# A change to a kernel

A Trainium2 kernel in raw Bass. Each change is traced through the code before it is run; then its result is given, and at the end why.

## The inputs

The reference program's inputs, by name, type and shape:

~~~text
L0_attn_x: float32 [8, 2048, 256]
L0_attn_Wqkv: float32 [256, 768]
L0_attn_bqkv: float32 [768]
L0_attn_Wg: float32 [256, 682]
L0_attn_bg: float32 [682]
L0_attn_Wu: float32 [256, 682]
L0_attn_bu: float32 [682]
L0_attn_Wd: float32 [682, 256]
L0_attn_bd: float32 [256]
L0_attn_g1: float32 [256]
L0_attn_b1: float32 [256]
L0_attn_g2: float32 [256]
L0_attn_b2: float32 [256]
L0_ffn_weight: float32 [256, 256]
~~~

## The kernel

This version passes the check below. Parts that the changes do not touch are left out, as marked.

~~~python
from contextlib import ExitStack
import concourse.bass as bass
from concourse import mybir
P = 128
D = 256
DC = D // P
H = 682
HF = H // P
HT = H - HF * P
HC = HF + 1
UT = 64
MAIN = 32
REM = HT - MAIN
TH = MAIN + 3 * REM
BIAS = UT + TH
BATCH, SEQ = 8, 2048
TOK = 512
TILES = TOK // P
PAIRS = TILES // 2
GROUPS = BATCH * SEQ // TOK
GPB = SEQ // TOK
LEAD = GPB + 1
# ... lines 23 to 28 left out
HRING = 3
KP = 2
KU = 2
SG = 3
RZ = 3
# ... lines 34 to 37 left out
XT = LEAD
TURNED = LEAD
BLOCK = 32
def steps(text):
    return [(name, int(n)) for name, n in (step.split() for step in text.split(","))]
def fill(text):
# ... lines 44 to 68 stand in the diff
    zT_high 0, zT_high 1, silu_gate 0, h_high 0, silu_gate 1, last_rows 0, h_high 1, silu_gate 2,
    h_high 2, last_rows 1, last_rows 2, silu_gate 3, silu_gate 4, h_high 3, last_rows 3, h_high 4,
    silu_gate 5, h_high 5""")
END_VECTOR = steps("""
    zT_low 0, ffn_rows 0, zT_low 1, ffn_rows 1, last_stats 0, h_rows 0, last_shift 0, h_low 0, h_rows 1,
    h_low 1, h_rows 2, h_rows 3, h_low 2, h_low 3, h_rows 4, h_low 4, h_rows 5, h_low 5""")
END_GPSIMD = steps("""
    z_g1 0, end_terms 0, last_rstd 0, last_gain 0, z_g1 1, z_g1 2, last_offset 0, z_g1 3, last_gate 0,
    last_gain 1, last_add 0, last_gain 2, last_offset 1, last_gate 1, last_add 1, last_offset 2,
    last_gain 3, last_gate 2, last_add 2, last_offset 3, tail_again 0, tail_again 1, last_gate 3,
    last_add 3""")
DRAIN_VECTOR = steps("""
    ffn_rows 0, ffn_rows 1, last_stats 0, end_rows 0""")
FILL_JOBS = fill("""
    warm 9 0, warm 9 1, warm 9 2, TX 0 0, TX 0 1, K 0 0, K 0 1, warm 0 0, warm 0 1, XK 0 0, TX 1 0,
    XK 0 1, TX 1 1, XK 0 2, XK 0 3, K 1 0, K 1 1, warm 1 0, setup_bias_0 0 0, warm 1 1,
# ... lines 85 to 101 stand in the diff
    a_stats 2 0, k_add 1 0, setup_d_bias 0 0, k_add 1 1, k_max 1 0, a_norm 2 0, k_max 1 1, xT_low 2 0,
# ... lines 103 to 117 stand in the diff
    a, q, f = i + LEAD, i + 1, i
    if i < 0:
        return FILL_JOBS
    jobs = []
    for kind, n in order_of(i, FILL_JOBS, TENSOR_JOBS, END_JOBS):
        g = {"K": a, "XK": a, "TX": a + 1, "G": f, "U": f, "GU": f, "D": f - 1 if n >= LATE_D else f}.get(kind, q)
        if 0 <= g < GROUPS and (kind != "KV" or q % GPB == 0) and (kind, g, n) not in FILL_JOBS:
            jobs.append((kind, g, n))
# ... lines 126 to 129 left out
ITERATIONS = range(-1, GROUPS + 1)
SETUP_JOBS = ("setup_bias_0", "setup_bias_1", "setup_bias_2", "setup_sum", "setup_transposes")
OWN_BANK = ("D", "XK")
# ... lines 133 to 136 left out
def build_kernel(nc, x, wqkv, bqkv, wg, bg, wu, bu, wd, bd, g1, b1, g2, b2, wt, out):
# ... lines 138 to 144 left out
    with ctx:
        def sb(name, shape, dt=f32):
            return ctx.enter_context(nc.sbuf_tensor(name, shape, dt))
        def sem(name):
            return ctx.enter_context(nc.semaphore(name))
# ... lines 150 to 179 left out
        xn = sb("xn", [P, TILES, D])
# ... lines 181 to 189 left out
        kp = sb("kp", [P, KP, 2, D])
# ... lines 191 to 197 left out
        qp = sb("qp", [P, DC, TOK])
        qp_h = sb("qp_h", [P, DC, TOK], f32r)
        qp_l = sb("qp_l", [P, DC, TOK], f32r)
# ... lines 201 to 203 left out
        rz = sb("rz", [P, RZ, TILES, D])
        zT_h = sb("zT_h", [P, DC, TOK], f32r)
        zT_l = sb("zT_l", [P, DC, TOK], f32r)
        sg = sb("sg", [P, SG, TILES, D])
        hs = sb("hs", [P, 2, TOK])
        h_h = sb("h_h", [P, HRING, TOK], f32r)
        h_l = sb("h_l", [P, HRING, TOK], f32r)
        ht = sb("ht", [P, TOK], f32r)
# ... lines 212 to 216 left out
        s_w = {n: sem("s_load_" + n) for n in ("qk", "t", "bk", "gu", "d", "v")}
        s_clear = sem("s_clear")
        s_mask = sem("s_mask")
        s_vec = sem("s_vec")
        s_b1w = sem("s_b1w")
        s_hb1 = sem("s_hb1")
        s_xa = [sem(f"s_xa{n}") for n in range(2)]
        s_xq = [sem(f"s_xq{n}") for n in range(3)]
        s_out = [sem(f"s_out{n}") for n in range(RZ)]
# ... lines 226 to 235 stand in the diff
        def parts3(hi_l, lo_l, hi_r, lo_r):
            return ((hi_l, hi_r), (lo_l, hi_r), (hi_l, lo_r))
        def job_bank(kind, g, n):
            return bank[NUMBER[kind, g, n] % RING]
        def hidden(g, c):
            return job_bank("U", g, c) if c < HF else hs[:, (HC * g + c) % 2, :]
        def normed(g):
            return xq[:, 0, :, :] if g < PLAIN and g % 2 else xn[:, :, :]
# ... lines 244 to 249 stand in the diff
            return len(range(TURNED + (g - TURNED) % 2, g + 1, 2))
        def freed(kind, g, n):
# ... lines 252 to 258 stand in the diff
            }[kind]
# ... lines 260 to 265 stand in the diff
        raw_qk = qp
        raw_t = hs
        rz_row = rz[:, :, :, :].rearrange("p a t d -> p (a t d)")
        raw_all = rz_row[:, 0:DC * NGU].rearrange("p (c n) -> p c n", c=DC)
        raw_gu, raw_tail = raw_all[:, :, 0:2 * HF * P], raw_all[:, :, 2 * HF * P:NGU]
        raw_d = sg[:, :, :, :].rearrange("p a t d -> p (a t) d")
        def run_steps(order, table):
            done = () if table["at"] < 0 else FILLED
            for name, *at in order:
# ... lines 275 to 277 left out
                elif 0 <= g < GROUPS and (name, g, at[-1]) not in done:
                    step(g, at[-1])
        @block.sync
        def _(eng):
            def load_xa(g):
                if g - 2 >= TURNED:
                    eng.wait_ge(S["xTl"], PAIRS * (g - 1))
                elif g >= 2:
                    eng.wait_ge(S["xn"], TILES * (g - 1))
# ... lines 287 to 291 left out
            def turn_out(g):
                eng.wait_ge(S["tn"], g - TURNED + 1)
                if g - 2 >= TURNED:
                    eng.wait_ge(s_land[g % 2], 16 * turns(g - 2))
                blocks = turned[g % 2].rearrange("(j r) (q n) -> q r j n", r=BLOCK, n=P)
                for q_ in range(P // BLOCK):
                    part = xa[q_ * BLOCK:(q_ + 1) * BLOCK, g % 2, :, :].rearrange("p t d -> p (t d)")
                    eng.dma_start(blocks[q_], part.rearrange("p (j n) -> p j n", n=P)).then_inc(s_turned[g % 2], 16)
            def turn_in(g):
# ... lines 301 to 306 stand in the diff
            eng.dma_start(raw_qk[:, :, :], rows(wqkv[:, 0:2 * D])).then_inc(s_w["qk"], 16)
            eng.dma_start(bk1b[:, :], row(bqkv[D:2 * D]).to_broadcast([P, D])).then_inc(s_w["bk"], 16)
            load_xa(1)
            eng.dma_start(raw_t[:, :, 0:D], rows(wt)).then_inc(s_w["t"], 16)
            eng.wait_ge(s_clear, 3)
            for dst, v in ((bvb[:, :], bqkv[2 * D:3 * D]), (g1b[:, :], g1), (g2b[:, :], g2), (b2b[:, :], b2)):
                eng.dma_start(dst, row(v).to_broadcast([P, D])).then_inc(s_vec, 16)
            with nc.allow_non_contiguous_dma(reason="a few vectors as columns"):
                for dst, v in ((bq[:, :], bqkv[0:D]), (g1c[:, :], g1), (b1c[:, :], b1)):
                    eng.dma_start(dst, v.rearrange("(c p) -> p c", p=P)).then_inc(s_vec, 16)
# ... lines 317 to 342 left out
            for i in ITERATIONS:
                a, q, last = i + LEAD, i + 1, i - 1
                if i == -1:
# ... lines 346 to 348 left out
                    eng.wait_ge(S["XK"], TILES * PLAIN)
# ... lines 350 to 357 left out
                            at = 2 * HF * P + tail
                            eng.dma_start(hb1[0:TH, n * HC + HF:(n + 1) * HC],
                                          b1w[at:at + TH].rearrange("(c p) -> p c", p=TH)).then_inc(s_hb1, 16)
                if a + 2 < GROUPS:
                    load_xa(a + 2)
# ... lines 363 to 371 stand in the diff
            eng.dma_start(out_v[last][:, 0:FIRST_OUT, :], rz[:, last % RZ, 0:FIRST_OUT, :])\
               .then_inc(s_out[last % RZ], 16)
            eng.wait_ge(S["o_last"], TILES)
            eng.dma_start(out_v[last][:, FIRST_OUT:TILES, :], rz[:, last % RZ, FIRST_OUT:TILES, :])\
               .then_inc(s_out_rest, 16)
            for n in range(RZ):
                eng.wait_ge(s_out[n], 16 * len(range(n, GROUPS, RZ)))
            eng.wait_ge(s_out_rest, 16)
        @block.gpsimd
        def _(eng):
# ... lines 382 to 393 left out
            for n, (mask, tests, rows_) in enumerate((
                    (less_w, ((ALU.is_ge, BIAS - REM, 1), (ALU.not_equal, BIAS, 1)), slice(MAIN, UT)),
                    (less_h, ((ALU.is_ge, BIAS - 2 * REM, 1), (ALU.is_ge, BIAS - REM - 1, -1)), slice(UT, UT + MAIN)))):
# ... lines 397 to 406 left out
            def rstd(k, g, dst):
# ... lines 408 to 417 left out
            def xn_low(g, p):
                if g < PLAIN:
                    return
                eng.wait_ge(S["xh"], PAIRS * (g - PLAIN) + p + 1)
                if g > PLAIN:
                    eng.wait_ge(S["XK"], TILES * g)
                t = slice(2 * p, 2 * p + 2)
                eng.tensor_tensor(xn_l[:, t, :], xn[:, t, :], xn_h[:, t, :].bitcast(f32),
                                  ALU.subtract).then_inc(S["xl"], 1)
            def sum_k(g, t):
                n, slot = TILES * g + t, (g // GPB) % 2
                part = kp[:, (n // 2) % KP, t % 2, :]
                eng.wait_ge(S["kp"], n // 2 + 1)
                if g % GPB == 0 and t == 0:
                    if g >= 2 * GPB:
                        eng.wait_ge(S["KV"], DC * (g // GPB - 1))
                    eng.tensor_copy(ksum[:, slot, :], part).then_inc(S["ks"], 1)
                else:
                    eng.wait_ge(S["ks"], n)
                    eng.tensor_tensor(ksum[:, slot, :], ksum[:, slot, :], part, ALU.add).then_inc(S["ks"], 1)
            def each_tile(v):
                return v[:, :].unsqueeze(1).to_broadcast([P, TILES, D])
            def last_gain(g, t):
                if g < GROUPS - 1:
                    row_ = rz[:, g % RZ, t, :]
                    eng.wait_ge(S["n2"], TILES * g + t + 1)
                    eng.tensor_tensor(row_, row_, g2b[:, :], ALU.mult).then_inc(S["a"], 1)
            def last_offset(g, t):
                if g < GROUPS - 1:
                    row_ = rz[:, g % RZ, t, :]
                    eng.wait_ge(S["a"], TILES * g + t + 1)
                    eng.tensor_tensor(row_, row_, b2b[:, :], ALU.add).then_inc(S["b"], 1)
            def last_gate(g, t):
                if g < GROUPS - 1:
                    row_ = rz[:, g % RZ, t, :]
                    eng.wait_ge(S["b"], TILES * g + t + 1)
                    eng.wait_ge(S["sg"], PAIRS * g + t // 2 + 1)
                    eng.tensor_tensor(row_, row_, sg[:, g % SG, t, :], ALU.mult).then_inc(S["c"], 1)
            def last_add(g, t):
                if g < GROUPS - 1:
                    row_ = rz[:, g % RZ, t, :]
                    eng.wait_ge(S["c"], TILES * g + t + 1)
                    eng.tensor_tensor(row_, row_, xq[:, g % 3, t, :], ALU.add).then_inc(S["o"], 1)
            def end_terms(g, _):
                spare = rz[:, (g + 1) % RZ, :, :]
                eng.wait_ge(S["sg"], PAIRS * (g + 1))
                eng.wait_ge(s_out[(g + 1) % RZ], 16 * ((g + 1) // RZ))
                eng.tensor_tensor(spare, sg[:, g % SG, :, :], each_tile(b2b), ALU.mult).then_inc(S["bs"], 1)
                eng.wait_ge(S["bs"], 1)
                eng.tensor_tensor(sg[:, g % SG, :, :], sg[:, g % SG, :, :], each_tile(g2b), ALU.mult)\
                   .then_inc(S["gs"], 1)
# ... lines 469 to 475 stand in the diff
            def tail_again(g, n):
                eng.wait_ge(S["h"], HC * (g + 1))
                if g:
                    eng.wait_ge(S["D"], HC * g)
                if n:
# ... lines 481 to 484 left out
            def setup_d_low():
                eng.wait_ge(S["w_dh"], 1)
                eng.tensor_tensor(wd_l[:, 0:HF, :], raw_d[:, 0:HF, :], wd_h[:, 0:HF, :].bitcast(f32),
                                  ALU.subtract).then_inc(S["w_dl"], 1)
            for i in ITERATIONS:
                a, q, f, last = i + LEAD, i + 1, i, i - 1
                run_steps(order_of(i, FILL_GPSIMD, GPSIMD_STEPS, END_GPSIMD), {
                    "at": i,                    "xn_low": (a, xn_low), "sum_k": (a, sum_k), "z_g1": (f, z_g1), "tail_again": (f, tail_again), "last_gain": (last, last_gain), "last_offset": (last, last_offset),
                    "last_gate": (last, last_gate), "last_add": (last, last_add),
                    "end_terms": (f, end_terms),
                    "a_rstd": (a + 1, lambda g, _: rstd(0, g, rstd0[:, g % LN0, :])),
                    "q_rstd": (q, lambda g, _: rstd(1, g, rstd1[:, :])),
                    "last_rstd": (last, lambda g, _: rstd(2, g, rstd2[:, :])), "setup_d_low": (a, setup_d_low)})
        @block.scalar
        def _(eng):
            def act(out_, in_, func, name, **kw):
                return eng.activation(out_, in_, func, **kw).then_inc(S[name], 1)
            def xn_high(g, p):
                t = slice(2 * p, 2 * p + 2)
                if g < PLAIN:
                    return
                eng.wait_ge(S["xn"], TILES * g + 2 * p + 2)
                if g > PLAIN:
                    eng.wait_ge(S["XK"], TILES * g)
                act(xn_h[:, t, :], xn[:, t, :], ACT.Copy, "xh")
            def xT_high(g, p):
                if g < TURNED:
                    eng.wait_ge(S["TX"], PAIRS * g + p + 1)
                    act(xT_h[:, g % XT, :, p * D:(p + 1) * D],
                        job_bank("TX", g, p)[:, :].rearrange("p (c n) -> p c n", c=DC), ACT.Copy, "xTh")
            def x_high(g, c):
                if g >= TURNED:
                    eng.wait_ge(s_land[g % 2], 16 * turns(g))
                    if g >= XT:
                        eng.wait_ge(S["Q"], DC * (g - XT + 1))
                        eng.wait_ge(S["B"], PAIRS * (g - XT + 1))
                    act(in_blocks(xT_h[:, g % XT, c, :]), landed(g, c), ACT.Copy, "xTh")
            def k_exp(g, p):
                n = PAIRS * g + p
                part = ku[:, n % KU, :, :]
                eng.wait_ge(S["k1"], n + 1)
                if n >= KU:
                    eng.wait_ge(S["kp"], n - KU + 1)
                act(part, kp[:, n % KP, :, :], ACT.Relu, "mK", scale=-1.0, bias=ones[:, 0:1])
                eng.wait_ge(S["mK"], n + 1)
                act(part, part, ACT.Exp, "eK", scale=-1.0)
            def k_high(g, p):
                if g < PLAIN:
                    return
                n = PAIRS * g + p
                eng.wait_ge(S["kp"], n + 1)
                if g > PLAIN:
                    eng.wait_ge(S["XK"], TILES * (g - 1) + 2 * p + 2)
                act(kp_h[:, 2 * p:2 * p + 2, :], kp[:, n % KP, :, :], ACT.Copy, "kph")
# ... lines 539 to 545 stand in the diff
                eng.wait_ge(S["mQ"], DC * g + c + 1)
                act(qp[:, c, :], qp[:, c, :], ACT.Exp, "eQ", scale=-1.0)
            def q_high(g, c):
                eng.wait_ge(S["qp"], DC * g + c + 1)
                if g:
                    eng.wait_ge(S["N"], TILES * g)
                act(qp_h[:, c, :], qp[:, c, :], ACT.Copy, "qph")
            def x_res(g, t):
                eng.wait_ge(s_xq[g % 3], 16 * (g // 3 + 1))
                eng.wait_ge(S["nm0"], g + 1)
                if g >= RZ and t == 0:
                    eng.wait_ge(s_out[g % RZ], 16 * (g // RZ))
                act(rz[:, g % RZ, t, :], xq[:, g % 3, t, :], ACT.Identity, "xr",
                    scale=rstd0[:, g % LN0, t:t + 1], bias=nmr0[:, g % LN0, t:t + 1])
            def z_rows(g, t):
                eng.wait_ge(S["nm1"], g + 1)
                act(rz[:, g % RZ, t, :], rz[:, g % RZ, t, :], ACT.Identity, "z",
                    scale=rstd1[:, t:t + 1], bias=nmr1[:, t:t + 1])
            def last_rows(g, t):
                if g < GROUPS - 1:
# ... lines 566 to 577 stand in the diff
                    eng.wait_ge(S["G"], 2 * (HF * g + c) + 1)
                    src = job_bank("G", g, c)
                else:
                    eng.wait_ge(S["GU"], g + 1)
                    src = job_bank("GU", g, c)
# ... lines 583 to 587 left out
                if c == 0 and (g + 1) % GPB == 0 and g + 1 < GROUPS:
                    eng.wait_ge(S["KV"], DC * ((g + 1) // GPB + 1))
                act(hs[0:rows, n % 2, :], src[0:rows, :], ACT.Silu, "S", bias=hb[0:rows, c:c + 1])
            def h_high(g, c):
                n, rows = HC * g + c, P if c < HF else TH
                eng.wait_ge(S["h"], n + 1)
                if c < HF:
# ... lines 595 to 598 left out
                    dst = h_h[:, m % HRING, :]
                else:
                    if g:
                        eng.wait_ge(S["D"], HC * g)
                    dst = ht[UT:UT + rows, :]
                act(dst, hidden(g, c)[0:rows, :], ACT.Copy, "hh")
            def xk_copy(g, _):
                if g % GPB == 0:
                    eng.wait_ge(S["XK"], TILES * (g + GPB))
                    if g == 0:
                        eng.wait_ge(S["w_ternT"], 1)
                    if g:
                        eng.wait_ge(S["KV"], DC * (g // GPB))
                        eng.wait_ge(S["h"], HC * (g - 1))
                    act(xk, xk_bank[:, :].rearrange("p (c n) -> p c n", c=DC), ACT.Copy, "xk")
            def kv_high(g, c):
                if g % GPB == 0:
                    eng.wait_ge(S["kv"], DC * (g // GPB) + c + 1)
                    if g:
                        eng.wait_ge(S["N"], TILES * g)
                    act(kv_h[:, c, :], job_bank("KV", g, c)[:, 0:KVW], ACT.Copy, "kvh")
            def silu_tern(g, p):
                eng.wait_ge(S["B"], PAIRS * g + p + 1)
# ... lines 622 to 649 left out
            for i in ITERATIONS:
                a, q, f, last = i + LEAD, i + 1, i, i - 1
# ... lines 652 to 663 left out
        def _(eng):
# ... lines 665 to 680 left out
            def a_stats(g, _=0):
# ... lines 682 to 685 left out
            def a_norm(g, _=0):
                eng.wait_ge(S["rs0"], g + 1)
                if 2 <= g <= PLAIN:
                    eng.wait_ge(S["XK"], TILES * (g - 1))
                if g > PLAIN:
                    eng.wait_ge(S["xl"], PAIRS * (g - PLAIN))
                    eng.wait_ge(S["TX"], PAIRS * min(g, TURNED))
                if g > TURNED:
                    eng.wait_ge(S["tn"], g - TURNED)
                for t in range(TILES):
                    eng.tensor_scalar(normed(g)[:, t, :], xa[:, g % 2, t, :], mv[:, 0, t, 0:1],
                                      rstd0[:, g % LN0, t:t + 1], ALU.subtract, ALU.mult).then_inc(S["xn"], 1)
                if g >= LN0:
                    eng.wait_ge(S["xr"], TILES * (g - LN0 + 1))
                eng.scalar_tensor_tensor(out=nmr0[:, g % LN0, :], in0=mv[:, 0, :, 0], scalar=-1.0,
                                         in1=rstd0[:, g % LN0, :], op0=ALU.mult, op1=ALU.mult).then_inc(S["nm0"], 1)
            def x_turn(g, _=0):
                if g >= TURNED:
                    eng.wait_ge(S["xn"], TILES * (g + 1))
                    whole = xa[:, g % 2, :, :].rearrange("p t d -> p (t d)")
                    eng.transpose(whole.rearrange("p (j t n) -> p t j n", t=TILES, n=BLOCK),
                                  xn[:, :, :].rearrange("p t (j n) -> p t j n", n=BLOCK)).then_inc(S["tn"], 1)
            def x_low(g, c):
                if g >= TURNED:
                    eng.wait_ge(S["xTh"], DC * g + c + 1)
                    eng.tensor_tensor(in_blocks(xT_l[:, g % XT, c, :]), landed(g, c),
                                      in_blocks(xT_h[:, g % XT, c, :]).bitcast(f32),
                                      ALU.subtract).then_inc(S["xTl"], 1)
            def xT_low(g, p):
                if g >= TURNED:
                    return
                eng.wait_ge(S["xTh"], PAIRS * g + p + 1)
                cols = slice(p * D, (p + 1) * D)
                eng.tensor_tensor(xT_l[:, g % XT, :, cols],
                                  job_bank("TX", g, p)[:, :].rearrange("p (c n) -> p c n", c=DC),
                                  xT_h[:, g % XT, :, cols].bitcast(f32), ALU.subtract).then_inc(S["xTl"], 1)
            def k_add(g, p):
                n = PAIRS * g + p
                eng.wait_ge(S["K"], n + 1)
                if n >= KP:
                    eng.wait_ge(S["ks"], 2 * (n - KP + 1))
                    if n - KP < PAIRS * PLAIN:
                        eng.wait_ge(S["XK"], 2 * (n - KP + 1))
                eng.tensor_tensor(kp[:, n % KP, :, :], job_bank("K", g, p)[:, :].rearrange("p (t n) -> p t n", t=2),
                                  bk1b[:, :].unsqueeze(1).to_broadcast([P, 2, D]), ALU.add).then_inc(S["k1"], 1)
            def k_max(g, p):
                n = PAIRS * g + p
                eng.wait_ge(S["eK"], n + 1)
                eng.tensor_tensor(kp[:, n % KP, :, :], kp[:, n % KP, :, :], ku[:, n % KU, :, :],
                                  ALU.max).then_inc(S["kp"], 1)
            def k_low(g, p):
                if g < PLAIN:
                    return
                n = PAIRS * g + p
                eng.wait_ge(S["kph"], n - PAIRS * PLAIN + 1)
                pair = slice(2 * p, 2 * p + 2)
                eng.tensor_tensor(kp_l[:, pair, :], kp[:, n % KP, :, :], kp_h[:, pair, :].bitcast(f32),
                                  ALU.subtract).then_inc(S["kpl"], 1)
            def q_elu(g, c):
                n = DC * g + c
                eng.wait_ge(S["eQ"], n + 1)
                eng.scalar_tensor_tensor(out=qp[:, c, :], in0=job_bank("Q", g, c)[:, :],
                                         scalar=bq1[:, c:c + 1], in1=qp[:, c, :],
                                         op0=ALU.add, op1=ALU.max).then_inc(S["qp"], 1)
            def q_low(g, c):
                eng.wait_ge(S["qph"], DC * g + c + 1)
                eng.tensor_tensor(qp_l[:, c, :], qp[:, c, :], qp_h[:, c, :].bitcast(f32),
                                  ALU.subtract).then_inc(S["qpl"], 1)
            def attn(g, t):
                n, num = TILES * g + t, job_bank("N", g, t)
                eng.wait_ge(S["N"], n + 1)
# ... lines 757 to 762 left out
                eng.scalar_tensor_tensor(out=rz[:, g % RZ, t, :], in0=num[:, 0:D],
                                         scalar=den[:, n % 2, 1:2], in1=rz[:, g % RZ, t, :],
                                         op0=ALU.mult, op1=ALU.add).then_inc(S["r"], 1)
                eng.wait_ge(S["r"], n + 1)
                stats(1, g, t, rz[:, g % RZ, t, :])
            def attn_norm(g, _=0):
                eng.wait_ge(S["rs1"], g + 1)
                if g:
# ... lines 771 to 782 stand in the diff
                    eng.wait_ge(S["G"], 2 * (HF * g + c + 1))
                    up = job_bank("U", g, c)[:, :]
                else:
                    up = job_bank("GU", g, c)[UT:UT + TH, :]
                eng.wait_ge(S["S"], n + 1)
                eng.scalar_tensor_tensor(out=hidden(g, c)[0:rows, :], in0=up,
# ... lines 789 to 791 left out
            def h_low(g, c):
                n, rows = HC * g + c, P if c < HF else TH
                eng.wait_ge(S["hh"], n + 1)
                if c < HF:
                    slot = (HF * g + c) % HRING
                    eng.tensor_tensor(h_l[:, slot, :], hidden(g, c)[:, :], h_h[:, slot, :].bitcast(f32),
                                      ALU.subtract).then_inc(S["hl"], 1)
                else:
                    part = ht[UT:UT + TH, :]
                    eng.scalar_tensor_tensor(out=part, in0=part.bitcast(f32), scalar=less_h[UT:UT + TH, 0:1],
                                             in1=hidden(g, c)[0:TH, :], op0=ALU.mult, op1=ALU.add)\
                       .then_inc(S["hl"], 1)
            def ffn_rows(g, p):
                eng.wait_ge(S["D"], HC * (g + 1))
                eng.wait_ge(S["zg"], TILES * g + 2 * p + 2)
                pair = rz[:, g % RZ, 2 * p:2 * p + 2, :]
                eng.tensor_tensor(pair, d_bank[p][:, :].rearrange("p (t n) -> p t n", t=2), pair,
                                  ALU.add).then_inc(S["r2"], 1)
            def last_stats(g, _=0):
                for t in range(TILES):
                    eng.wait_ge(S["r2"], PAIRS * g + t // 2 + 1)
                    stats(2, g, t, rz[:, g % RZ, t, :])
                aggregate(2, g)
            def last_shift(g, _=0):
                if g < GROUPS - 1:
# ... lines 817 to 821 left out
            def end_rows(g, _=0):
                eng.wait_ge(S["ag2"], TILES * (g + 1))
                eng.wait_ge(S["gs"], 1)
                for t in range(TILES):
                    row_ = rz[:, g % RZ, t, :]
                    eng.scalar_tensor_tensor(out=row_, in0=row_, scalar=mv[:, 2, t, 0:1], in1=sg[:, g % SG, t, :],
                                             op0=ALU.subtract, op1=ALU.mult).then_inc(S["a_last"], 1)
# ... lines 829 to 835 left out
            def kv_bias(g, c):
                if g % GPB == 0:
                    eng.wait_ge(S["KV"], DC * (g // GPB) + c + 1)
                    kv = job_bank("KV", g, c)
                    eng.scalar_tensor_tensor(out=kv[:, 0:D], in0=bvb[:, :], scalar=kv[:, D:D + 1],
                                             in1=kv[:, 0:D], op0=ALU.mult, op1=ALU.add).then_inc(S["kv"], 1)
            def kv_low(g, c):
                if g % GPB == 0:
                    eng.wait_ge(S["kvh"], DC * (g // GPB) + c + 1)
                    eng.tensor_tensor(kv_l[:, c, :], job_bank("KV", g, c)[:, 0:KVW],
                                      kv_h[:, c, :].bitcast(f32), ALU.subtract).then_inc(S["kvl"], 1)
# ... lines 847 to 849 left out
            def setup_qk_low(half):
                w = slice(half * D, (half + 1) * D)
                eng.wait_ge(S["w_qkh"], 2 - half)
                eng.tensor_tensor(wqk_l[:, :, w], raw_qk[:, :, w], wqk_h[:, :, w].bitcast(f32),
                                  ALU.subtract).then_inc(S["w_qkl"], 1)
# ... lines 855 to 876 left out
            def setup_hidden_biases():
                eng.wait_ge(s_vec, 16 * VECTORS)
                eng.wait_ge(s_hb1, 16 * 4)
                eng.tensor_tensor(cols(hb)[:, :, 0:HF], cols(hb1)[:, :, 0:HF],
                                  cols(hb0)[:, :, 0:HF], ALU.add).then_inc(S["w_hb"], 1)
                eng.tensor_tensor(cols(hb)[0:TH, :, HF:HC], cols(hb1)[0:TH, :, HF:HC],
                                  cols(hb0)[0:TH, :, HF:HC], ALU.add).then_inc(S["w_hb"], 1)
            def setup_gu_low(c):
                eng.wait_ge(S["w_guh"], c + 1)
                eng.scalar_tensor_tensor(out=wgu_l[:, c, :], in0=raw_all[:, c, :], scalar=g1c[:, c:c + 1],
                                         in1=wgu_h[:, c, :].bitcast(f32), op0=ALU.mult, op1=ALU.subtract)\
                   .then_inc(S["w_gul"], 1)
            def setup_d_bias():
                low = slice(UT + MAIN, P)
# ... lines 891 to 893 left out
            def setup_d_tail():
# ... lines 895 to 899 left out
            def cols(t):
                return t[:, 0:2 * HC].rearrange("p (a c) -> p a c", a=2)
            for i in ITERATIONS:
                a, q, f, last = i + LEAD, i + 1, i, i - 1
                run_steps(order_of(i, FILL_VECTOR, VECTOR_STEPS, END_VECTOR, DRAIN_VECTOR), {
                    "at": i, "setup_d_tail": (a, setup_d_tail), "setup_hidden_biases": (a, setup_hidden_biases),
                    "setup_bk": (a, setup_bk), "setup_k_low": (a, lambda: setup_qk_low(1)),
                    "setup_d_bias": (a, setup_d_bias), "setup_q_low": (a, lambda: setup_qk_low(0)), "setup_bq": (a, setup_bq),
                    "setup_gu_low_0": (a, lambda: setup_gu_low(0)), "setup_gu_low_1": (a, lambda: setup_gu_low(1)),
                    "setup_ternary": (a, setup_ternary), "setup_ternary_parts": (a, setup_ternary_parts),
                    "zT_low": (f, zT_low), "a_stats": (a + 1, a_stats), "q_elu": (q, q_elu), "k_add": (a, k_add),
                    "q_low": (q, q_low), "k_max": (a, k_max), "k_low": (a, k_low), "kv_bias": (q, kv_bias),
# ... lines 912 to 918 stand in the diff
            def products(dst, pairs, name, first=True, last=True, **kw):
                for n, (left, right) in enumerate(pairs):
                    ins = eng.matmul(dst, left, right, start=first and n == 0,
                                     stop=last and n == len(pairs) - 1, **kw)
                if name:
                    ins.then_inc(S[name], 1)
            def x_parts(g, t):
                s = slice(t * P, (t + 1) * P)
                return [(xT_h[:, g % XT, c, s], xT_l[:, g % XT, c, s]) for c in range(DC)]
            def transposes(dst, src, p, name):
                for c in range(DC):
                    for t in range(2):
                        ins = eng.transpose(dst[:, c * D + t * P:c * D + (t + 1) * P],
                                            src[:, 2 * p + t, c * P:(c + 1) * P], ident[:, :])
                ins.then_inc(S[name], 1)
# ... lines 934 to 942 stand in the diff
                    eng.wait_ge(S["w_qkl"], 1)
                w = slice(D, 2 * D)
                for t in range(2):
                    products(dst[:, t * D:(t + 1) * D], [
                        pair for c, (xh, xl) in enumerate(x_parts(g, 2 * p + t))
                        for pair in parts3(xh, xl, wqk_h[:, c, w], wqk_l[:, c, w])], "K" if t else None)
            def B(g, p, dst):
                if g == 0 and p == 0:
                    eng.wait_ge(S["w_tern_r"], 1)
                for t in range(2):
                    products(dst[:, t * D:(t + 1) * D],
                             [(part, tern[:, c, :]) for c, parts in enumerate(x_parts(g, 2 * p + t))
                              for part in parts], "B" if t else None)
            def Q(g, c, dst):
                eng.wait_ge(S["xTl"], PAIRS * (g + 1))
                if g == 0:
                    eng.wait_ge(S["w_qkl"], 2)
                w = slice(c * P, (c + 1) * P)
                products(dst[:, :], [
                    pair for k in range(DC)
                    for pair in parts3(wqk_h[:, k, w], wqk_l[:, k, w],
                                       xT_h[:, g % XT, k, :], xT_l[:, g % XT, k, :])], "Q")
            def XK(g, t):
                n, of = TILES * (g % GPB) + t, TILES * GPB
                pair = PAIRS * g + t // 2
                if g < PLAIN:
                    eng.wait_ge(S["kp"], pair + 1)
                else:
                    eng.wait_ge(S["kpl"], pair - PAIRS * PLAIN + 1)
                    eng.wait_ge(S["xl"], pair - PAIRS * PLAIN + 1)
                if n == 0:
                    eng.wait_ge(S["xk"], g // GPB)
                for c in range(DC):
                    w = slice(c * P, (c + 1) * P)
                    products(xk_bank[:, c * D:(c + 1) * D],
# ... lines 978 to 980 left out
                             last=n == of - 1, skip_group_check=True)
            def KV(g, c, dst):
                batch = g // GPB
                eng.wait_ge(S["xk"], batch + 1)
                eng.wait_ge(S["ks"], TILES * (g + GPB))
# ... lines 986 to 990 left out
            def N(g, t, dst):
                eng.wait_ge(S["qpl"], DC * (g + 1))
                eng.wait_ge(S["kvl"], DC * (g // GPB + 1))
# ... lines 994 to 997 left out
            def gate_or_up(g, at, dst, name):
                eng.wait_ge(S["zTl"], PAIRS * (g + 1))
# ... lines 1000 to 1005 left out
            def G(g, c, dst):
                gate_or_up(g, c * P, dst, "G")
            def U(g, c, dst):
                gate_or_up(g, (HF + c) * P, dst, "G")
            def GU(g, c, dst):
                gate_or_up(g, 2 * HF * P, dst, "GU")
            def Dn(g, c):
                eng.wait_ge(S["hl"], HC * g + c + 1)
                if c == 0:
                    eng.wait_ge(S["r2"], PAIRS * g)
# ... lines 1016 to 1021 left out
                for t in range(TILES):
                    s = slice(t * P, (t + 1) * P)
# ... lines 1024 to 1027 left out
                    products(d_bank[t // 2][:, (t % 2) * D:(t % 2 + 1) * D],
                             pairs, "D" if t == TILES - 1 else None, first=c == 0 and t % 2 == 0,
                             last=c == HC - 1, skip_group_check=True)
# ... lines 1031 to 1038 left out
            def warm(g, n, dst):
                products(dst[:, :], [(ht[:, 0:P], ht[:, :])] * WARM_PRODUCTS, "warm")
# ... lines 1041 to 1043 left out
                eng.matmul(d_bank[1][:, 0:1], ht[:, 0:P].bitcast(f32), tscale[:, 2:3], start=True, stop=True)\
                   .then_inc(S["w_sum"], 1)
            def setup_transposes():
                eng.wait_ge(S["w_tern"], 1)
                for k in range(DC):
                    for o in range(DC):
# ... lines 1050 to 1056 stand in the diff
                     "setup_transposes": setup_transposes}
            eng.wait_ge(s_cst, 7)
            for i in ITERATIONS:
                for kind, g, n in schedule(i):
                    if kind == "XK":
                        XK(g, n)
                    elif kind == "D":
                        Dn(g, n)
                    elif kind in setup:
                        setup[kind]()
                    else:
                        number = NUMBER[kind, g, n]
# ... lines 1069 to 1071 left out
                        run[kind](g, n, bank[number % RING])
# ... lines 1073 to 1075 left out
def kernel(**inputs):
# ... lines 1077 to 1082 left out
    for name in _INS:
        a = _np.ascontiguousarray(inputs[name])
        arrays[f"in_{name}_dram"] = a
        args.append(nc.dram_tensor(f"in_{name}_dram", a.shape, _mybir.dt.from_np(a.dtype), kind="ExternalInput").ap())
    args.append(nc.dram_tensor("out_dram", _OUT, _mybir.dt.float32, kind="ExternalOutput").ap())
# ... lines 1088 to 1090 left out
~~~

## The check

Each version is built for the chip and then run in the instruction-level simulator with its race detector on. The run must end, and the outputs must be finite and agree with the reference within bounds. A version can fail by a data race, a semaphore race, a deadlock, NaN or inf, wrong values, a read of memory that it has not written, or a refusal by the build. The simulator fills memory that was never written with NaN and refuses most reads of bytes that still belong to an earlier tile.

## Change 1, to the kernel above

~~~diff
--- before.py
+++ after.py
@@ -44,25 +44,25 @@
     return [(name, int(g), int(n)) for name, g, n in (step.split() for step in text.split(","))]
 LATE_D = 4
 TENSOR_JOBS = steps("""
-    Q 0, K 0, D 4, Q 1, KV 0, KV 1, D 5, K 1, G 0, U 0, G 1, U 1, G 2, B 0, N 0, N 1, U 2, N 2, B 1,
-    N 3, G 3, D 0, D 1, U 3, G 4, XK 0, U 4, XK 1, XK 2, XK 3, GU 5, D 2, TZ 0, D 3, TZ 1""")
+    Q 0, Q 1, D 4, KV 0, KV 1, D 5, K 0, K 1, G 0, U 0, B 0, N 0, N 1, N 2, N 3, G 1, U 1, B 1, G 2,
+    U 2, D 0, G 3, D 1, U 3, XK 0, XK 1, G 4, U 4, D 2, XK 2, XK 3, GU 5, D 3""")
 SCALAR_STEPS = steps("""
-    zT_high 0, zT_high 1, xk_copy 0, q_exp 0, q_exp 1, q_high 0, x_res 0, kv_high 0, kv_high 1,
-    q_high 1, k_exp 0, silu_gate 0, silu_gate 1, h_high 0, x_res 1, h_high 1, last_rows 0, silu_tern 0,
-    last_rows 1, silu_gate 2, x_res 2, x_res 3, k_high 0, last_rows 2, h_high 2, k_exp 1, silu_gate 3,
-    silu_tern 1, k_high 1, last_rows 3, h_high 3, silu_gate 4, z_rows 0, z_rows 1, z_rows 2, h_high 4,
-    x_high 0, x_high 1, z_rows 3, silu_gate 5, xn_high 0, h_high 5, xn_high 1""")
+    zT_high 0, zT_high 1, xk_copy 0, q_exp 0, q_exp 1, q_high 0, q_high 1, kv_high 0, kv_high 1,
+    k_exp 0, k_exp 1, x_res 0, x_res 1, x_res 2, x_res 3, silu_gate 0, silu_tern 0, h_high 0,
+    silu_gate 1, last_rows 0, last_rows 1, h_high 1, last_rows 2, last_rows 3, z_rows 0, z_rows 1,
+    z_rows 2, z_rows 3, silu_tern 1, silu_gate 2, k_high 0, k_high 1, h_high 2, silu_gate 3, h_high 3,
+    x_high 0, x_high 1, silu_gate 4, h_high 4, xn_high 0, xn_high 1, silu_gate 5, h_high 5""")
 VECTOR_STEPS = steps("""
-    zT_low 0, zT_low 1, a_stats 0, k_add 0, q_elu 0, kv_bias 0, ffn_rows 0, kv_bias 1, q_elu 1, q_low 0,
-    kv_low 0, ffn_rows 1, kv_low 1, k_add 1, q_low 1, k_max 0, last_stats 0, h_rows 0, h_rows 1,
-    h_low 0, last_shift 0, h_low 1, attn 0, attn 1, a_norm 0, x_turn 0, h_rows 2, attn 2, attn 3,
-    h_low 2, k_low 0, q_aggregate 0, h_rows 3, k_max 1, k_low 1, h_low 3, attn_norm 0, h_rows 4,
-    h_rows 5, h_low 4, x_low 0, x_low 1, h_low 5""")
+    zT_low 0, zT_low 1, a_stats 0, q_elu 0, q_elu 1, q_low 0, q_low 1, kv_bias 0, kv_bias 1, kv_low 0,
+    kv_low 1, ffn_rows 0, k_add 0, k_add 1, ffn_rows 1, last_stats 0, h_rows 0, k_max 0, k_max 1,
+    attn 0, attn 1, h_low 0, attn 2, attn 3, q_aggregate 0, last_shift 0, h_rows 1, attn_norm 0,
+    h_low 1, a_norm 0, x_turn 0, h_rows 2, h_low 2, z_turn 0, h_rows 3, h_low 3, k_low 0, k_low 1,
+    h_rows 4, h_low 4, x_low 0, x_low 1, h_rows 5, h_low 5""")
 GPSIMD_STEPS = steps("""
-    xn_low 0, z_g1 0, z_g1 1, z_g1 2, z_g1 3, a_rstd 0, last_rstd 0, xn_low 1, last_gain 0, sum_k 0,
-    sum_k 1, last_gain 1, last_offset 0, last_offset 1, last_gate 0, last_add 0, last_gain 2,
-    last_gate 1, last_offset 2, q_rstd 0, sum_k 2, last_gate 2, last_gain 3, last_offset 3, last_gate 3,
-    last_add 1, sum_k 3, last_add 2, last_add 3, tail_again 0, tail_again 1""")
+    z_g1 0, xn_low 0, xn_low 1, z_g1 1, a_rstd 0, z_g1 2, z_g1 3, last_rstd 0, sum_k 0, sum_k 1,
+    sum_k 2, sum_k 3, last_gain 0, last_offset 0, last_gate 0, last_add 0, q_rstd 0, last_gain 1,
+    last_offset 1, last_gate 1, last_add 1, last_gain 2, last_offset 2, last_gate 2, last_add 2,
+    last_gain 3, last_offset 3, last_gate 3, last_add 3, tail_again 0, tail_again 1""")
 END_JOBS = steps("""
     D 4, D 5, G 0, U 0, G 1, U 1, G 2, D 0, U 2, G 3, D 1, U 3, G 4, D 2, U 4, GU 5, D 3""")
 END_SCALAR = steps("""
@@ -85,17 +85,17 @@
     setup_bias_1 0 0, XK 1 0, TX 2 0, XK 1 1, TX 2 1, setup_sum 0 0, XK 1 2, XK 1 3, K 2 0, K 2 1,
     setup_bias_2 0 0, warm 2 0, warm 2 1, XK 2 0, TX 3 0, XK 2 1, TX 3 1, XK 2 2, XK 2 3, K 3 0, K 3 1,
     warm 3 0, warm 3 1, setup_transposes 0 0, XK 3 0, TX 4 0, XK 3 1, TX 4 1, XK 3 2, XK 3 3, Q 0 0,
-    K 4 0, Q 0 1, KV 0 0, KV 0 1, K 4 1, B 0 0, N 0 0, N 0 1, N 0 2, B 0 1, N 0 3, XK 4 0, XK 4 1,
-    XK 4 2, XK 4 3, TZ 0 0, TZ 0 1""")
+    Q 0 1, KV 0 0, KV 0 1, K 4 0, K 4 1, B 0 0, N 0 0, N 0 1, N 0 2, N 0 3, B 0 1, XK 4 0, XK 4 1,
+    XK 4 2, XK 4 3""")
 FILL_SCALAR = fill("""
     setup_k_high 0 0, xT_high 0 0, xT_high 0 1, k_exp 0 0, k_exp 0 1, setup_abs 0 0,
     setup_gu_high_0 0 0, xT_high 1 0, xT_high 1 1, setup_q_high 0 0, k_exp 1 0, k_exp 1 1,
     setup_row_0 0 0, setup_row_1 0 0, xT_high 2 0, xT_high 2 1, setup_d_high 0 0, k_exp 2 0,
     setup_row_2 0 0, k_exp 2 1, xT_high 3 0, xT_high 3 1, k_exp 3 0, k_exp 3 1, xn_high 4 0,
     setup_gu_high_1 0 0, xT_high 4 0, xT_high 4 1, xn_high 4 1, xk_copy 0 0, q_exp 0 0, q_exp 0 1,
-    q_high 0 0, x_res 0 0, kv_high 0 0, kv_high 0 1, q_high 0 1, k_exp 4 0, x_res 0 1, silu_tern 0 0,
-    x_res 0 2, x_res 0 3, k_high 4 0, k_exp 4 1, silu_tern 0 1, k_high 4 1, z_rows 0 0, z_rows 0 1,
-    z_rows 0 2, x_high 5 0, x_high 5 1, z_rows 0 3, xn_high 5 0, xn_high 5 1""")
+    q_high 0 0, q_high 0 1, kv_high 0 0, kv_high 0 1, k_exp 4 0, k_exp 4 1, x_res 0 0, x_res 0 1,
+    x_res 0 2, x_res 0 3, silu_tern 0 0, z_rows 0 0, z_rows 0 1, z_rows 0 2, z_rows 0 3, silu_tern 0 1,
+    k_high 4 0, k_high 4 1, x_high 5 0, x_high 5 1, xn_high 5 0, xn_high 5 1""")
 FILL_VECTOR = fill("""
     a_stats 0 0, a_norm 0 0, setup_bk 0 0, setup_k_low 0 0, xT_low 0 0, xT_low 0 1, a_stats 1 0,
     k_add 0 0, k_add 0 1, k_max 0 0, a_norm 1 0, k_max 0 1, xT_low 1 0, xT_low 1 1, setup_q_low 0 0,
@@ -103,15 +103,15 @@
     xT_low 2 1, a_stats 3 0, setup_bq 0 0, k_add 2 0, setup_gu_low_0 0 0, k_add 2 1, k_max 2 0,
     a_norm 3 0, k_max 2 1, xT_low 3 0, xT_low 3 1, a_stats 4 0, k_add 3 0, setup_ternary 0 0, k_add 3 1,
     k_max 3 0, a_norm 4 0, k_max 3 1, setup_gu_low_1 0 0, xT_low 4 0, setup_ternary_parts 0 0,
-    xT_low 4 1, a_stats 5 0, k_add 4 0, q_elu 0 0, kv_bias 0 0, kv_bias 0 1, q_elu 0 1, q_low 0 0,
-    kv_low 0 0, kv_low 0 1, k_add 4 1, q_low 0 1, k_max 4 0, attn 0 0, attn 0 1, a_norm 5 0, x_turn 5 0,
-    attn 0 2, attn 0 3, k_low 4 0, q_aggregate 0 0, k_max 4 1, k_low 4 1, attn_norm 0 0, x_low 5 0,
-    x_low 5 1, setup_d_tail 0 0, setup_hidden_biases 0 0""")
+    xT_low 4 1, a_stats 5 0, q_elu 0 0, q_elu 0 1, q_low 0 0, q_low 0 1, kv_bias 0 0, kv_bias 0 1,
+    kv_low 0 0, kv_low 0 1, k_add 4 0, k_add 4 1, k_max 4 0, k_max 4 1, attn 0 0, attn 0 1, attn 0 2,
+    attn 0 3, q_aggregate 0 0, attn_norm 0 0, a_norm 5 0, x_turn 5 0, z_turn 0 0, k_low 4 0, k_low 4 1,
+    x_low 5 0, x_low 5 1, setup_d_tail 0 0, setup_hidden_biases 0 0""")
 FILL_GPSIMD = fill("""
     a_rstd 0 0, a_rstd 1 0, sum_k 0 0, sum_k 0 1, sum_k 0 2, sum_k 0 3, a_rstd 2 0, sum_k 1 0,
     sum_k 1 1, sum_k 1 2, sum_k 1 3, a_rstd 3 0, sum_k 2 0, sum_k 2 1, sum_k 2 2, setup_d_low 0 0,
-    sum_k 2 3, a_rstd 4 0, sum_k 3 0, sum_k 3 1, sum_k 3 2, sum_k 3 3, xn_low 4 0, a_rstd 5 0,
-    xn_low 4 1, sum_k 4 0, sum_k 4 1, q_rstd 0 0, sum_k 4 2, sum_k 4 3""")
+    sum_k 2 3, a_rstd 4 0, sum_k 3 0, sum_k 3 1, sum_k 3 2, sum_k 3 3, xn_low 4 0, xn_low 4 1,
+    a_rstd 5 0, sum_k 4 0, sum_k 4 1, sum_k 4 2, sum_k 4 3, q_rstd 0 0""")
 def order_of(i, fill, steady, end, drain=()):
     return fill if i < 0 else steady if i < GROUPS - 1 else end if i < GROUPS else drain or end
 def schedule(i):
@@ -226,10 +226,12 @@
         s_out_rest = sem("s_out_rest")
         s_turned = [sem(f"s_turned{n}") for n in range(2)]
         s_land = [sem(f"s_land{n}") for n in range(2)]
+        s_zturned = sem("s_zturned")
+        s_zland = sem("s_zland")
         s_cst = sem("s_cst")
         names = ("warm w_bq1 w_bk w_qkh w_qkl w_abs w_sum w_scale w_half "
                  "w_neg w_tern w_ternT w_tern_r w_b1w w_row w_hb w_guh w_gul w_db w_dh w_dl w_dt "
-                 "bn0 ag0 ve0 rs0 xn nm0 xh xl tn TX xTh xTl K k1 mK eK kp kph kpl ks XK xk KV kv kvh kvl "
+                 "bn0 ag0 ve0 rs0 xn nm0 xh xl tn tz TX xTh xTl K k1 mK eK kp kph kpl ks XK xk KV kv kvh kvl "
                  "Q mQ eQ qp qph qpl N d1 d2 xr r bn1 ag1 ve1 rs1 nm1 z TZ zTh zTl zg B sg "
                  "G GU S h hh hl ha D r2 bn2 ag2 ve2 rs2 nm2 n2 a b c o bs gs xb a_last o_last").split()
         S = {n: sem("s_" + n) for n in names}
@@ -244,6 +246,8 @@
         def landed(g, c):
             part = xa[:, g % 2, 2 * c:2 * c + 2, :].rearrange("p b d -> p (b d)")
             return part.rearrange("p (q t j) -> p t q j", t=TILES, j=BLOCK)
+        def z_landed(c):
+            return qp[:, c, :].rearrange("p (q t j) -> p t q j", t=TILES, j=BLOCK)
         def in_blocks(part):
             return part.rearrange("p (t q j) -> p t q j", t=TILES, j=BLOCK)
         def turns(g):
@@ -252,7 +256,7 @@
             return {
                 "TX": ("xTl", PAIRS * g + n + 1), "K": ("k1", PAIRS * g + n + 1),
                 "Q": ("qp", DC * g + n + 1), "KV": ("kvl", DC * (g // GPB) + n + 1),
-                "N": ("r", TILES * g + n + 1), "TZ": ("zTl", PAIRS * g + n + 1),
+                "N": ("r", TILES * g + n + 1),
                 "B": ("sg", PAIRS * g + n + 1), "G": ("S", HC * g + n + 1),
                 "warm": ("warm", WARMS.index((kind, g, n)) + 1 if kind == "warm" else 0),
                 "U": ("hl", HC * g + n + 1), "GU": ("h", HC * g + n + 1),
@@ -260,6 +264,7 @@
         bias_line = xq[:, 1:3, :, :].rearrange("p a t d -> p (a t d)")[0:1, 0:NGU]
         b1w = nc.dram_tensor("b1w", (NGU,), f32, kind="Internal").ap()
         turned = nc.dram_tensor("turned", (2, D, TOK), f32, kind="Internal").ap()
+        z_turned = nc.dram_tensor("z_turned", (D, TOK), f32, kind="Internal").ap()
         ROW_PARTS = [slice(at, min(at + 512, NGU)) for at in range(0, NGU, 512)]
         block = ctx.enter_context(nc.Block())
         xk = hs[:, 0, :].rearrange("p (c n) -> p c n", c=DC)
@@ -301,6 +306,17 @@
                 eng.wait_ge(s_turned[g % 2], 16 * TILES * turns(g))
                 eng.dma_start(xa[:, g % 2, :, :].rearrange("p (c b) d -> p c (b d)", c=DC),
                               turned[g % 2].rearrange("(c p) n -> p c n", p=P)).then_inc(s_land[g % 2], 16)
+            def z_turn_out(g):
+                eng.wait_ge(S["tz"], g + 1)
+                if g:
+                    eng.wait_ge(s_zland, 16 * g)
+                blocks = z_turned.rearrange("(j r) (q n) -> q r j n", r=BLOCK, n=P)
+                for q_ in range(P // BLOCK):
+                    part = qp[q_ * BLOCK:(q_ + 1) * BLOCK, :, :].rearrange("p c n -> p (c n)")
+                    eng.dma_start(blocks[q_], part.rearrange("p (j n) -> p j n", n=P)).then_inc(s_zturned, 16)
+            def z_turn_in(g):
+                eng.wait_ge(s_zturned, 16 * TILES * (g + 1))
+                eng.dma_start(qp[:, :, :], z_turned.rearrange("(c p) n -> p c n", p=P)).then_inc(s_zland, 16)
             def rows(v):
                 return v.rearrange("(c p) n -> p c n", p=P)
             load_xa(0)
@@ -363,9 +379,13 @@
                 if TURNED <= a + 1 < GROUPS:
                     turn_out(a + 1)
                     turn_in(a + 1)
+                if 0 <= q < GROUPS:
+                    z_turn_out(q)
                 if 0 <= last < GROUPS - 1:
                     eng.wait_ge(S["o"], TILES * (last + 1))
                     eng.dma_start(out_v[last], rz[:, last % RZ, :, :]).then_inc(s_out[last % RZ], 16)
+                if 0 <= q < GROUPS:
+                    z_turn_in(q)
                 if 3 <= q + 1 < GROUPS:
                     load_xq(q + 1)
             eng.wait_ge(S["o_last"], FIRST_OUT)
@@ -469,7 +489,7 @@
                 eng.tensor_tensor(xq[:, g % 3, :, :], xq[:, g % 3, :, :], spare, ALU.add).then_inc(S["xb"], 1)
             def z_g1(g, t):
                 row_ = rz[:, g % RZ, t, :]
-                eng.wait_ge(S["TZ"], PAIRS * g + t // 2 + 1)
+                eng.wait_ge(S["tz"], g + 1)
                 if g == 0:
                     eng.wait_ge(s_vec, 16 * VECTORS)
                 eng.tensor_tensor(row_, row_, g1b[:, :], ALU.mult).then_inc(S["zg"], 1)
@@ -539,7 +559,7 @@
             def q_exp(g, c):
                 eng.wait_ge(S["Q"], DC * g + c + 1)
                 if g:
-                    eng.wait_ge(S["qpl"], DC * (g - 1) + c + 1)
+                    eng.wait_ge(S["zTl"], DC * g)
                 if g == 0:
                     eng.wait_ge(S["w_bq1"], 2)
                 act(qp[:, c, :], job_bank("Q", g, c)[:, :], ACT.Relu, "mQ", scale=-1.0, bias=nbq[:, c:c + 1])
@@ -566,12 +586,11 @@
                     eng.wait_ge(S["nm2"], g + 1)
                     act(rz[:, g % RZ, t, :], rz[:, g % RZ, t, :], ACT.Identity, "n2",
                         scale=rstd2[:, t:t + 1], bias=nmr2[:, t:t + 1])
-            def zT_high(g, p):
-                eng.wait_ge(S["TZ"], PAIRS * g + p + 1)
+            def zT_high(g, c):
+                eng.wait_ge(s_zland, 16 * (g + 1))
                 if g:
                     eng.wait_ge(S["GU"], g)
-                act(zT_h[:, :, p * D:(p + 1) * D],
-                    job_bank("TZ", g, p)[:, :].rearrange("p (c n) -> p c n", c=DC), ACT.Copy, "zTh")
+                act(in_blocks(zT_h[:, c, :]), z_landed(c), ACT.Copy, "zTh")
             def silu_gate(g, c):
                 n, rows = HC * g + c, P if c < HF else TH
                 if c < HF:
@@ -771,12 +790,16 @@
                     eng.wait_ge(S["z"], TILES * g)
                 eng.scalar_tensor_tensor(out=nmr1[:, :], in0=mv[:, 1, :, 0], scalar=-1.0,
                                          in1=rstd1[:, :], op0=ALU.mult, op1=ALU.mult).then_inc(S["nm1"], 1)
-            def zT_low(g, p):
-                eng.wait_ge(S["zTh"], PAIRS * g + p + 1)
-                cols = slice(p * D, (p + 1) * D)
-                eng.tensor_tensor(zT_l[:, :, cols],
-                                  job_bank("TZ", g, p)[:, :].rearrange("p (c n) -> p c n", c=DC),
-                                  zT_h[:, :, cols].bitcast(f32), ALU.subtract).then_inc(S["zTl"], 1)
+            def z_turn(g, _=0):
+                eng.wait_ge(S["z"], TILES * (g + 1))
+                eng.wait_ge(S["qph"], DC * (g + 1))
+                whole = qp[:, :, :].rearrange("p c n -> p (c n)")
+                eng.transpose(whole.rearrange("p (j t n) -> p t j n", t=TILES, n=BLOCK),
+                              rz[:, g % RZ, :, :].rearrange("p t (j n) -> p t j n", n=BLOCK)).then_inc(S["tz"], 1)
+            def zT_low(g, c):
+                eng.wait_ge(S["zTh"], DC * g + c + 1)
+                eng.tensor_tensor(in_blocks(zT_l[:, c, :]), z_landed(c),
+                                  in_blocks(zT_h[:, c, :]).bitcast(f32), ALU.subtract).then_inc(S["zTl"], 1)
             def h_rows(g, c):
                 n, rows = HC * g + c, P if c < HF else TH
                 if c < HF:
@@ -912,7 +935,7 @@
                     "kv_low": (q, kv_low), "ffn_rows": (last, ffn_rows),
                     "h_rows": (f, h_rows), "attn": (q, attn), "h_low": (f, h_low), "a_norm": (a + 1, a_norm), "x_turn": (a + 1, x_turn), "x_low": (a + 1, x_low),
                     "q_aggregate": (q, lambda g, _: aggregate(1, g)), "last_stats": (last, last_stats),
-                    "attn_norm": (q, attn_norm), "last_shift": (last, last_shift),
+                    "attn_norm": (q, attn_norm), "z_turn": (q, z_turn), "last_shift": (last, last_shift),
                     "end_rows": (last, end_rows), "xT_low": (a + 1, xT_low)})
         @block.tensor
         def _(eng):
@@ -934,9 +957,6 @@
             def TX(g, p, dst):
                 eng.wait_ge(S["xn"], TILES * g + 2 * p + 2)
                 transposes(dst, normed(g), p, "TX")
-            def TZ(g, p, dst):
-                eng.wait_ge(S["z"], TILES * g + 2 * p + 2)
-                transposes(dst, rz[:, g % RZ, :, :], p, "TZ")
             def K(g, p, dst):
                 eng.wait_ge(S["xTl"], PAIRS * g + p + 1 if g < TURNED else PAIRS * (g + 1))
                 if g == 0 and p == 0:
@@ -1050,7 +1070,7 @@
                         ins = eng.transpose(d_bank[1][:, k * D + o * P:k * D + (o + 1) * P],
                                             raw_t[:, o, k * P:(k + 1) * P], ident[:, :])
                 ins.then_inc(S["w_ternT"], 1)
-            run = {"TX": TX, "TZ": TZ, "K": K, "B": B, "Q": Q, "KV": KV, "N": N, "G": G, "U": U, "GU": GU,
+            run = {"TX": TX, "K": K, "B": B, "Q": Q, "KV": KV, "N": N, "G": G, "U": U, "GU": GU,
                    "warm": warm}
             setup = {"setup_bias_0": lambda: bias_row(0), "setup_bias_1": lambda: bias_row(1),
                      "setup_bias_2": lambda: bias_row(2), "setup_sum": setup_sum,
~~~

### Trace

1. Hunks in order.
- TENSOR/SCALAR/VECTOR/GPSIMD_STEPS: reordered; `TZ` jobs removed, `z_turn 0` added on Vector.
- FILL lists: the same for iteration -1, with `z_turn 0 0`.
- Semaphores: `s_zturned`, `s_zland` and `tz` added.
- `z_landed(c)`: view of `qp`. `freed` loses `TZ`.
- DRAM `z_turned` (256, 512).
- Sync: `z_turn_out`, `z_turn_in`, called around the output store.
- `z_g1` waits on `tz`. `q_exp` waits on `zTl` instead of `qpl`.
- `zT_high`/`zT_low` go by feature chunk c and read `qp`.
- `z_turn` transposes `rz` into `qp`. `TZ` leaves the tensor code.

2. Layout. `rz` slot: 4 tiles × 256, with j=8 and n=32. The transpose output is viewed `"p (j t n) -> p t j n"`, so flat address = j·128+t·32+n. VectorE transposes 32×32 blocks (the Trainium skill, VectorE page). Partition q·32+r therefore holds z[token t·128+q·32+n, feature j·32+r]. `blocks[q_]` puts this at row j·32+r, column q·128+t·32+n. `z_turn_in` returns row c·128+p to `qp[p, c, :]`. `z_landed` reads `(q t j)` as t,q,j, and `in_blocks` writes `(t q j)` as t,q,j, which is token t·128+q·32+j. Sizes: 1024 floats per partition on both sides. The feature and token order is what G and U read.

3. Does any qp access overlap another? `q_exp` writes and `q_elu` writes; `q_high` and `q_low` read. `z_turn` waits `S["qph"] >= DC*(g+1)` for the ScalarE reads. For `q_low`, N waits `S["qpl"]`, attn waits N, attn_norm follows the statistics, and z waits on nm1, so `S["z"] >= TILES*(g+1)` is behind both lows. Out-DMAs wait `tz`; the in-DMA waits 16·4·(g+1) on `s_zturned`, exactly four DMAs of 16. For g=0: 64; g=1: 128; g=31: 2048. `zT_high` waits 16(g+1). `zT_low` waits zTh. `q_exp(g)` waits `zTl >= 2g`, every read of group g-1. Group 0 has no such wait, but `raw_qk` shares qp; `w_bq1 >= 2` was its guard before and stays. The removed qpl wait is implied by the chain above.

4. DRAM `z_turned`. The skill says DMAs on one queue are not ordered and a completion wait is needed. Out to in: `s_zturned` at its full count. In(g-1) to out(g): `eng.wait_ge(s_zland, 16 * g)`. Could increments of two groups meet one wait? Out(g+1) is issued only after in(g) has landed, so partial counts never mix. Closed.

5. `rz`. `z_turn` reads slot g%3 after all four z rows. `z_g1` writes only after `tz >= g+1`. The next writer is `ffn_rows`, behind zg. No other reader of z remains, as TZ is gone.

6. zT_h and zT_l. `zT_high(g)` waits `GU >= g`; GU 5 follows every G and U of its group on TensorE. zTl still rises twice a group (DC = PAIRS = 2), so `S["zTl"], PAIRS*(g+1)` in gate_or_up is right. Output f32r, source f32 in SBUF, both legal forms already used for x.

7. Bank ring. RING's line is left out; three other full-bank tensors (two `d_bank`, one `xk_bank`) suggest 5 of the 8. With KV: Q0 Q1 KV0 KV1 K0 K1 G0 U0 B0 N0 N1 N2 N3 G1 U1 B1 G2 U2 G3 U3 G4 U4 GU5. K1 needs qp 0; G0 qp 1; U0 and B0 kvl; N0 and N1 k1; N2 S0; N3 hl0; G1 sg0; U1 r0; B1 r1; G2 and U2 r2, r3; G3 S1; U3 hl1; G4 sg1; U4 S2; GU5 hl2.

8. Does N3 needing hl0 close a cycle? Vector has h_rows 0, k_max 0/1, attn 0/1, h_low 0, then attn 2/3. h_low 0 needs h_high 0, which stands behind silu_tern 0 and so B0; B0 is before N0 on TensorE. k_max needs k_exp, ahead of silu_gate 0 on Scalar. G1 needs only silu_tern 0, which is earlier than h_high 0. No cycle.

9. Does z_rows, now before silu_gate 2, stall? It needs attn_norm, hence q_rstd. GPSIMD runs last_gain 0 to last_add 0 first, which need last_rows 0, after silu_gate 1 and last_shift. last_shift precedes attn_norm; h_rows 1 needs G1/U1, whose banks are freed by sg0 and r0. All precede z_rows. Then a_norm, x_turn, h_rows 2 (silu_gate 2, freed r2/r3), h_low 2, z_turn. Closed.

10. Later tail: h_high 3 needs slot of D0, and D0 is before G3; h_high 4 needs D1, which is before U3. XK 0 needs k_low 0, after h_low 3; U3 is before XK 0. x_high needs s_land and B of group q, both earlier. D2 needs hl2, D3 hl3. Closed.

11. Variants. Without KV: K1 needs the prior U4's hl, G0 the prior GU's h, U0 qp 0, B0 qp 1; the rest is the same. From i=27, K disappears: at i=27 (q=28, KV present) N0 and N1 need kvl, which N needs anyway. At i=28 G0 needs prior S4, U0 hl4, B0 h5, N0 and N1 qp. All precede.

12. Sync order. `z_turn_in(q)` stands after the store's wait `S["o"] >= TILES*(last+1)`. Can that wait need z of q landed? The last_add steps belong to the same iteration and depend on n2, sg and xq, while zT_high(q) is in the next. turn_out and turn_in (a+1) come before and need tn, from x_turn before z_turn. load_xa(a+2) needs xTl of group a, done in the prior iteration. It delays only. z_turn_out(q) needs qp free of pending work; step 3 covers it.

13. Fill. Before Q 0 0 stand K31, warm, warm, TX40, TX41; K 4 1 needs qp 0, B0 qp 1, N0/N1 kvl, N2/N3 k1, B1 sg0. k_add 4 1 (n=9) needs ks 16 and XK 16, both group 3. k_exp 4 1 needs kp 8. a_norm 5 needs xl 2 from xn_low 4. z_turn 0 0 needs z_rows 0, issued ahead of silu_tern 0 1 and k_high. Sync does x turn 5, then z turn 0; x_low 5 does not wait on z. x_res 0 now comes later, so the staging in rz is freer than before.

14. Last. i=30 still uses the steady lists, so z_turn(31) and both sync halves run; i=31 has q=32, guarded by `0 <= q < GROUPS`. END lists read zland 512 and tz 32, both reached. Printed named semaphores total about 96, so three more fit.

15. kp ring: both k_add then both k_max use two slots each of kp and ku; each waits on the previous group's ks/kp only. k_low of the previous group reads kp an iteration back, and XK waits its kpl before the K that k_add waits for. hs: xk_copy of group q waits h through group q-2; silu_gate 0 waits KV when the batch turns. Closed; the wait lines of silu_gate at 583-587 are left out.

16. Weighing: no fault found. The riskiest access is the in-DMA overwriting qp and its reuse by `q_exp`, closed by `s_zturned` at full count and `eng.wait_ge(S["zTl"], DC * g)`. Remaining risk is a wait in unprinted lines meeting the new orders. The forecast is a pass.

Verdict before the run: it passes the check (chance of passing: 85 in 100).

### Result

The version passed the check.

## Why change 1 passed

A near version deadlocked:

~~~text
DeadlockException: Deadlock detected!
simulate(): machine quiescent with 13 timeline(s) still parked — deadlock:
  Core 0: DVE waits for PE, PE waits for DVE.
  Core 0: DVE is stuck at I-7723 (TensorScalarPtr, kernel.py:776): s_N (Sem182) is 7 and must be >= 8. PE I-13744 (Matmult, kernel.py:944) would add 1, but comes 6 instructions after I-13738, where PE is stuck; 120 more instructions would add to it.
  Core 0: PE is stuck at I-13738 (EventSemaphore, just before kernel.py:944): s_hl (Sem204) is 0 and must be >= 1. DVE I-7745 (TensorTensor, kernel.py:820) would add 1, but comes 13 instructions after I-7723, where DVE is stuck; 191 more instructions would add to it.
[cut]
~~~

From that version to this one:

~~~diff
--- before.py
+++ after.py
@@ -56,5 +56,5 @@
     zT_low 0, zT_low 1, a_stats 0, q_elu 0, q_elu 1, q_low 0, q_low 1, kv_bias 0, kv_bias 1, kv_low 0,
     kv_low 1, ffn_rows 0, k_add 0, k_add 1, ffn_rows 1, last_stats 0, h_rows 0, k_max 0, k_max 1,
-    attn 0, attn 1, attn 2, attn 3, q_aggregate 0, h_low 0, last_shift 0, h_rows 1, attn_norm 0,
+    attn 0, attn 1, h_low 0, attn 2, attn 3, q_aggregate 0, last_shift 0, h_rows 1, attn_norm 0,
     h_low 1, a_norm 0, x_turn 0, h_rows 2, h_low 2, z_turn 0, h_rows 3, h_low 3, k_low 0, k_low 1,
     h_rows 4, h_low 4, x_low 0, x_low 1, h_rows 5, h_low 5""")
~~~

The tightest place is `N 3`. Freed banks follow `bank[NUMBER[kind, g, n] % RING]`. `RING` is not printed, but five banks fit: in G0 U0 B0 N0 N1 N2 N3, `N 3` comes five jobs after `U 0` and takes its bank. `freed` gives `"U": ("hl", HC * g + n + 1)`, so `N 3` waits for `h_low 0`.

The near version ran `attn 2, attn 3, q_aggregate 0` before `h_low 0`. `attn 3` of group 1 needs s_N 8. The message shows DVE at I-7723 with s_N 7, and PE at I-13738 just before the `products` matmul, waiting for s_hl 1 at 0. DVE I-7745, the `h_low` that would add it, stands behind I-7723 on the in-order queue. That closes the cycle.

Here the order is `attn 0, attn 1, h_low 0, attn 2, attn 3`. `h_low 0` needs `h_high 0`, which stands after `silu_gate 0, silu_tern 0` on Scalar. Those need G0, U0 and B0, all before N0; of the N jobs, `attn 0` and `attn 1` need only N0 and N1. So `h_low 0` runs without N3.

The deciding rule, that a queue's waits must not depend on a later step of the same queue, comes from the code and the message. The new `qp` traffic is kept by `s_zturned` at full count and `eng.wait_ge(S["zTl"], DC * g)`.

The trace in hindsight. The forecast was right. Step 8 decided it, asking whether "N3 needing hl0" closes a cycle, which is the near version's deadlock. Its ring came from step 7's guess of 5 banks, on left-out lines; the message's s_hl wait before N3 fits it.

One sentence of step 14 is false: "Printed named semaphores total about 96". The `names` list alone holds 96; with the separate `sem(...)` calls the printed total is 123, still below the 256 on the core, of which some are reserved.

Step 3's "`w_bq1 >= 2` was its guard" rests on left-out lines. The printed guard of `raw_qk` is `eng.wait_ge(S["w_qkl"], 2)` in `Q`, which `q_exp` waits on.

The pass settles the doubt in step 16 about unprinted waits, for the simulator only; no chip run is shown.

To carry over. When step lists are reordered around a shared bank ring, number the jobs, find which step frees each reused bank, and check that this step stands on its engine before any step that waits for the job taking the bank.
